# A change to a kernel

A Trainium2 kernel in raw Bass. Each change is traced through the code before it is run; then its result is given, and at the end why.

## The inputs

The reference program's inputs, by name, type and shape:

~~~text
x: float32 [128, 64, 512]
adj: float32 [64, 64]
L0_gnn_bias: float32 [512]
L1_gnn_W_lang: float32 [512, 512]
L1_gnn_W_grav: float32 [512, 512]
L1_gnn_W_V: float32 [512, 512]
L1_gnn_W_O: float32 [512, 512]
L1_gnn_gate_logit: float32 []
L1_gnn_log_sigma: float32 []
~~~

## The kernel

This version passes the check below.

~~~python
import concourse.bass as bass
from concourse import mybir
from contextlib import ExitStack
def bass_two_layer_graph_resnorm(
    nc: bass.Bass,
    x: bass.AP,
    adj: bass.AP,
    bias: bass.AP,
    w_lang: bass.AP,
    w_grav: bass.AP,
    w_v: bass.AP,
    w_o: bass.AP,
    gate_logit: bass.AP,
    log_sigma: bass.AP,
    out: bass.AP,
):
    fp32 = mybir.dt.float32
    fp32r = mybir.dt.float32r
    ALU = mybir.AluOpType
    ACT = mybir.ActivationFunctionType
    B, N, D = x.shape
    R = 128
    NP = 4
    NG = B * N // (R * NP)
    DC = D // R
    GT = NP * R
    LN_EPS = 1e-5
    EPS = 1e-8
    L, G = 0, 1
    NBLK = DC * (DC + 1) // 2
    ROW_AT = [i * DC - i * (i - 1) // 2 for i in range(DC)]
    PROJ = [(L, 3), (L, 0), (L, 2), (L, 1), (G, 3), (G, 0), (G, 2), (G, 1)] + [("u", p) for p in range(NP)]
    NPROJ = len(PROJ)
    WARM_UP = 27
    NRING = 3
    NSETUP = 2 * DC + 2 * DC
    assert NG % 2 == 0 and NPROJ % NRING == 0
    def ring_of(k):
        return (NSETUP + k) % NRING
    x_v = x.rearrange("(g p b) n f -> g (b n) p f", p=NP, b=2)
    out_v = out.rearrange("(g p b) n f -> g (b n) p f", p=NP, b=2)
    ctx = ExitStack()
    with ctx:
        def sb(name, shape, dt=fp32):
            return ctx.enter_context(nc.sbuf_tensor(name, shape, dt))
        def pb(name):
            return ctx.enter_context(nc.psum_tensor(name, [R, 512], fp32))
        def sem(name):
            return ctx.enter_context(nc.semaphore(name))
        ident = sb("ident", [R, R])
        off_diag = sb("off_diag", [R, R])
        adj_bd = sb("adj_bd", [R, R])
        mask = sb("mask", [R, R])
        mix = sb("mix", [R, R])
        mix_hi = sb("mix_hi", [R, R], fp32r)
        mix_lo = sb("mix_lo", [R, R], fp32r)
        bias_bc = sb("bias_bc", [R, D])
        gates = sb("gates", [R, 2])
        gate_e = sb("gate_e", [R, 2])
        gate_t = sb("gate_t", [R, 4])
        inv_2s2 = sb("inv_2s2", [R, 1])
        mixw = sb("mixw", [R, 4])
        pow_neg_half = sb("pow_neg_half", [R, 2])
        T_hi = [sb(f"T_hi{s}", [R, NBLK, R], fp32r) for s in (L, G)]
        T_lo = [sb(f"T_lo{s}", [R, NBLK, R], fp32r) for s in (L, G)]
        M_hi = sb("M_hi", [R, DC, D], fp32r)
        M_lo = sb("M_lo", [R, DC, D], fp32r)
        x_sb = sb("x_sb", [R, NP, D])
        x_hi = sb("x_hi", [R, NP, D], fp32r)
        x_lo = sb("x_lo", [R, NP, D], fp32r)
        h_sb = [sb(f"h_sb{i}", [R, NP, D]) for i in range(2)]
        hT_hi = [sb(f"hT_hi{i}", [R, DC, GT], fp32r) for i in range(2)]
        hT_lo = [sb(f"hT_lo{i}", [R, DC, GT], fp32r) for i in range(2)]
        yT_hi = sb("yT_hi", [R, DC, 2, GT], fp32r)
        yT_lo = sb("yT_lo", [R, DC, 2, GT], fp32r)
        u_hi = sb("u_hi", [R, NP, D], fp32r)
        u_lo = sb("u_lo", [R, NP, D], fp32r)
        P_sb = [sb(f"P_sb{q}", [R, 2, 2, R]) for q in range(2)]
        diag_scr = sb("diag_scr", [R, 4, R])
        S2 = sb("S2", [R, 2, 2, R])
        X0 = sb("X0", [R, 2, R])
        X_l = sb("X_l", [R, 2, R])
        E_g = sb("E_g", [R, 2, R])
        X_g = sb("X_g", [R, 2, R])
        K_l = sb("K_l", [R, 2, R])
        K_sb = sb("K_sb", [R, 2, R])
        KT_hi = [sb(f"KT_hi{q}", [R, 2, R], fp32r) for q in range(2)]
        KT_lo = [sb(f"KT_lo{q}", [R, 2, R], fp32r) for q in range(2)]
        sq = [sb(f"sq{q}", [R, 2, 2]) for q in range(2)]
        sq_floor = [sb(f"sq_floor{q}", [R, 2]) for q in range(2)]
        inv_norm = [sb(f"inv_norm{q}", [R, 2]) for q in range(2)]
        sq_eps = [sb(f"sq_eps{q}", [R, 2]) for q in range(2)]
        floors = [sb(f"floors{q}", [R, 4]) for q in range(2)]
        sums = sb("sums", [R, 4])
        dens = sb("dens", [R, 4])
        recs = sb("recs", [R, 4])
        coef = sb("coef", [R, 4])
        y_bn = sb("y_bn", [R, NP, 6])
        y_mv = sb("y_mv", [R, NP, 2])
        y_ve = sb("y_ve", [R, NP])
        y_nm = sb("y_nm", [R, NP])
        y_rs = sb("y_rs", [R, NP])
        y_nb = sb("y_nb", [R, NP])
        z_bn = sb("z_bn", [R, NP, 6])
        z_mv = sb("z_mv", [R, NP, 2])
        z_ve = sb("z_ve", [R, NP])
        z_nm = sb("z_nm", [R, NP])
        z_rs = sb("z_rs", [R, NP])
        z_nb = sb("z_nb", [R, NP])
        o_sb = sb("o_sb", [R, NP, D])
        w_raw = [sb("w_raw", [R, DC, D]), o_sb, h_sb[1]]
        yT_w = [t[:, :, :, :].rearrange("p a s t -> p (a s t)") for t in (yT_hi, yT_lo)]
        def half(view, k):
            return view[:, k * DC * D:(k + 1) * DC * D].rearrange("p (c d) -> p c d", c=DC)
        W_hi = [half(yT_w[0], 0), half(yT_w[0], 1), u_hi[:, :, :], hT_hi[1][:, :, :]]
        W_lo = [half(yT_w[1], 0), half(yT_w[1], 1), u_lo[:, :, :], hT_lo[1][:, :, :]]
        ring = [pb(f"ring{i}") for i in range(NRING)]
        bank_x = pb("bank_x")
        bank_k = pb("bank_k")
        bank_p = pb("bank_p")
        bank_pt = pb("bank_pt")
        bank_r = pb("bank_r")
        hT_banks = [bank_x, bank_k, bank_pt, bank_r]
        p_ps = bank_p[:, :].rearrange("r (p s c) -> r p s c", p=2, s=2)
        last_p_ps = bank_x[:, :].rearrange("r (p s c) -> r p s c", p=2, s=2)
        pt_ps = bank_pt[:, :].rearrange("r (p s c) -> r p s c", p=2, s=2)
        row_ps = bank_r[:, 0:2 * R].rearrange("r (p c) -> r p c", p=2)
        kt_ps = bank_pt[:, 0:2 * R].rearrange("r (p c) -> r p c", p=2)
        last_kt_ps = bank_p[:, 0:2 * R].rearrange("r (p c) -> r p c", p=2)
        w_loaded = [sem(f"w_loaded{i}") for i in range(4)]
        adj_zeroed = sem("adj_zeroed")
        adj_loaded = sem("adj_loaded")
        bias_loaded = sem("bias_loaded")
        gates_loaded = sem("gates_loaded")
        ident_ready = sem("ident_ready")
        pow_ready = sem("pow_ready")
        mix_steps = sem("mix_steps")
        gate_exp = sem("gate_exp")
        gate_steps = sem("gate_steps")
        w_hi_done = sem("w_hi_done")
        w_lo_done = sem("w_lo_done")
        setup_done = sem("setup_done")
        setup_hi = sem("setup_hi")
        setup_split = sem("setup_split")
        x0_loaded = [sem(f"x0_loaded{c}") for c in range(2)]
        x_loaded = sem("x_loaded")
        x0_hi_done = sem("x0_hi_done")
        x_hi_done = sem("x_hi_done")
        x_lo_done = sem("x_lo_done")
        l0_done = sem("l0_done")
        y_added = sem("y_added")
        y_counted = sem("y_counted")
        y_stats = sem("y_stats")
        y_ve_done = sem("y_ve_done")
        y_rs_done = sem("y_rs_done")
        y_scale = sem("y_scale")
        h_ready = sem("h_ready")
        hT_done = sem("hT_done")
        hT_hi_done = sem("hT_hi_done")
        hT_split = sem("hT_split")
        proj_done = sem("proj_done")
        proj_hi = sem("proj_hi")
        proj_split = sem("proj_split")
        gram_done = sem("gram_done")
        p_copied = sem("p_copied")
        sq_done = sem("sq_done")
        floor_done = sem("floor_done")
        sq_eps_done = sem("sq_eps_done")
        floors_ready = sem("floors_ready")
        shift_done = sem("shift_done")
        cols_ready = sem("cols_ready")
        pt_done = sem("pt_done")
        rows_done = sem("rows_done")
        s2_done = sem("s2_done")
        x0_done = sem("x0_done")
        xl_done = sem("xl_done")
        exp_done = sem("exp_done")
        xg_done = sem("xg_done")
        dens_done = sem("dens_done")
        recs_done = sem("recs_done")
        coef_done = sem("coef_done")
        kl_done = sem("kl_done")
        k_done = sem("k_done")
        kt_done = sem("kt_done")
        kt_hi_done = sem("kt_hi_done")
        kt_split = sem("kt_split")
        ku_done = sem("ku_done")
        z_added = sem("z_added")
        z_counted = sem("z_counted")
        z_stats = sem("z_stats")
        z_ve_done = sem("z_ve_done")
        z_rs_done = sem("z_rs_done")
        z_scale = sem("z_scale")
        o_ready = sem("o_ready")
        o_last_ready = sem("o_last_ready")
        stored = [sem(f"stored{p}") for p in range(NP)]
        block = ctx.enter_context(nc.Block())
        def p_bank(g, q):
            return last_p_ps if isinstance(g, int) and g == NG - 1 and q else p_ps
        def kt_bank(g):
            return last_kt_ps if isinstance(g, int) and g == NG - 1 else kt_ps
        def parts(hi, lo, hi2, lo2):
            return [(hi, hi2), (hi, lo2), (lo, hi2)]
        def settle(engine):
            engine.nop(nofuse=True)
        @block.sync
        def _(sp):
            sp.dma_start(x_sb[:, 0:2, :], x_v[0][:, 0:2, :]).then_inc(x0_loaded[0], 16)
            sp.wait_ge(adj_zeroed, 1)
            for b in range(2):
                s = slice(b * N, (b + 1) * N)
                sp.dma_start(adj_bd[s, s], adj).then_inc(adj_loaded, 16)
            sp.dma_start(w_raw[0][:, :, :], w_lang.rearrange("(c p) d -> p c d", p=R)).then_inc(w_loaded[0], 16)
            sp.dma_start(bias_bc[:, :], bias.partition_broadcast(R)).then_inc(bias_loaded, 16)
            sp.dma_start(x_sb[:, 2:4, :], x_v[0][:, 2:4, :]).then_inc(x0_loaded[1], 16)
            sp.dma_start(gates[:, 0:1], gate_logit.partition_broadcast(R)).then_inc(gates_loaded, 16)
            sp.dma_start(gates[:, 1:2], log_sigma.partition_broadcast(R)).then_inc(gates_loaded, 16)
            for i, w in ((1, w_grav), (2, w_v)):
                sp.dma_start(w_raw[i][:, :, :], w.rearrange("(c p) d -> p c d", p=R)).then_inc(w_loaded[i], 16)
            sp.wait_ge(w_lo_done, DC)
            sp.dma_start(w_raw[0][:, :, :], w_o.rearrange("(c p) d -> p c d", p=R)).then_inc(w_loaded[3], 16)
            sp.wait_ge(x_lo_done, NP)
            sp.dma_start(x_sb[:, :, :], x_v[1]).then_inc(x_loaded, 16)
            def load(g):
                sp.wait_ge(x_lo_done, NP * g)
                sp.dma_start(x_sb[:, :, :], x_v[g]).then_inc(x_loaded, 16)
            def store(g):
                for p in range(NP):
                    if isinstance(g, int) and g == NG - 1 and p == NP - 1:
                        sp.wait_ge(o_last_ready, 1)
                    else:
                        sp.wait_ge(o_ready, NP * g + p + 1)
                    sp.dma_start(out_v[g][:, p, :], o_sb[:, p, :]).then_inc(stored[p], 16)
            load(2)
            with sp.Fori(1, NG - 2, 1) as g:
                load(g + 2)
                store(g - 1)
            store(NG - 3)
            store(NG - 2)
            store(NG - 1)
            for p in range(NP):
                sp.wait_ge(stored[p], 16 * NG)
        @block.tensor
        def _(pe):
            def layer0(g, p):
                pe.wait_ge(x_lo_done, NP * g + p + 1)
                if p >= 2:
                    pe.wait_ge(y_added, NP * g + p - 1)
                elif p == 1 and not (isinstance(g, int) and g < 2):
                    pe.wait_ge(p_copied, 2 * g - 2)
                bank = (bank_x, bank_p)[p % 2]
                for n, (w, r) in enumerate(parts(mix_hi, mix_lo, x_hi, x_lo)):
                    last = pe.matmul(bank[:, :], w[:, :], r[:, p, :], start=n == 0, stop=n == 2)
                last.then_inc(l0_done, 1)
            def transpose_h(g, par, p):
                pe.wait_ge(h_ready, NP * g + p + 1)
                if p == 0:
                    pe.wait_ge(y_added, NP * g + 3)
                elif isinstance(g, int) and g < 2:
                    pass
                elif p == 2:
                    pe.wait_ge(kt_split, 2 * g - 2)
                else:
                    pe.wait_ge(z_added, NP * g - NP)
                for c in range(DC):
                    last = pe.transpose(hT_banks[p][:, c * R:(c + 1) * R], h_sb[par][:, p, c * R:(c + 1) * R], ident[:, :])
                last.then_inc(hT_done, 1)
            def project(g, par, k):
                kind, j = PROJ[k]
                if k == 0:
                    pe.wait_ge(hT_split, NP * g + NP)
                if isinstance(g, int) and g == 0 and k < NRING:
                    pe.wait_ge(setup_split, NSETUP - NRING + 1 + k)
                else:
                    pe.wait_ge(proj_split, NPROJ * g + k - NRING + 1)
                bank = ring[ring_of(k)]
                if kind == "u":
                    s = slice(j * R, (j + 1) * R)
                    terms = [(a[:, i, s], b[:, i, :]) for i in range(DC)
                             for a, b in parts(hT_hi[par], hT_lo[par], M_hi, M_lo)]
                else:
                    terms = [(a[:, ROW_AT[i] + j - i, :], b[:, i, :]) for i in range(j + 1)
                             for a, b in parts(T_hi[kind], T_lo[kind], hT_hi[par], hT_lo[par])]
                for n, (a, b) in enumerate(terms):
                    last = pe.matmul(bank[:, :], a, b, start=n == 0, stop=n == len(terms) - 1)
                last.then_inc(proj_done, 1)
            def gram(g, par, q):
                pe.wait_ge(proj_split, NPROJ * g + 2 * DC)
                if isinstance(g, int) and g == NG - 1:
                    if not q:
                        pe.wait_ge(p_copied, 2 * g)
                elif q:
                    pe.wait_ge(p_copied, 2 * g + q)
                else:
                    pe.wait_ge(y_added, NP * g + 2 * NP)
                for pp in range(2):
                    s = slice((2 * q + pp) * R, (2 * q + pp + 1) * R)
                    terms = [(a[:, i, s], b[:, i, :, s]) for i in range(DC)
                             for a, b in parts(hT_hi[par], hT_lo[par], yT_hi, yT_lo)]
                    for n, (a, b) in enumerate(terms):
                        last = pe.matmul(p_bank(g, q)[:, pp, :, :], a, b, start=n == 0, stop=n == len(terms) - 1)
                last.then_inc(gram_done, 1)
            def transpose_p(g, q):
                d = 2 * g + q
                pe.wait_ge(shift_done, d + 1)
                if q:
                    pe.wait_ge(s2_done, d)
                for pp in range(2):
                    for s in (L, G):
                        last = pe.transpose(pt_ps[:, pp, s, :], P_sb[q][:, pp, s, :], ident[:, :])
                last.then_inc(pt_done, 1)
                pe.wait_ge(cols_ready, d + 1)
                if q:
                    pe.wait_ge(x0_done, d)
                for pp in range(2):
                    last = pe.transpose(row_ps[:, pp, :], inv_norm[q][:, pp:pp + 1].to_broadcast([R, R]), ident[:, :])
                last.then_inc(rows_done, 1)
            def transpose_k(g, q):
                pe.wait_ge(k_done, 2 * g + q + 1)
                if not (isinstance(g, int) and g == NG - 1):
                    pe.wait_ge(s2_done, 2 * g + 2)
                if q:
                    pe.wait_ge(kt_split, 2 * g + 1)
                for pp in range(2):
                    last = pe.transpose(kt_bank(g)[:, pp, :], K_sb[:, pp, :], ident[:, :])
                last.then_inc(kt_done, 1)
            def apply_k(g, p):
                pe.wait_ge(kt_split, 2 * g + p // 2 + 1)
                pe.wait_ge(proj_split, NPROJ * g + 2 * DC + p + 1)
                if p == 1:
                    pe.wait_ge(x0_done, 2 * g + 2)
                elif p >= 2:
                    pe.wait_ge(z_added, NP * g + p - 1)
                bank = (bank_k, bank_r)[p % 2]
                for n, (a, b) in enumerate(parts(KT_hi[p // 2], KT_lo[p // 2], u_hi, u_lo)):
                    last = pe.matmul(bank[:, :], a[:, p % 2, :], b[:, p, :], start=n == 0, stop=n == 2)
                last.then_inc(ku_done, 1)
            def step(g, par, tail=True):
                project(g, par, 0)
                if tail:
                    transpose_p(g - 1, 0)
                project(g, par, 1)
                project(g, par, 2)
                project(g, par, 3)
                if tail:
                    transpose_p(g - 1, 1)
                project(g, par, 4)
                if tail:
                    transpose_k(g - 1, 0)
                project(g, par, 5)
                project(g, par, 6)
                if tail:
                    apply_k(g - 1, 0)
                    apply_k(g - 1, 1)
                project(g, par, 7)
                if tail:
                    transpose_k(g - 1, 1)
                layer0(g + 1, 0)
                layer0(g + 1, 1)
                project(g, par, 8)
                if tail:
                    apply_k(g - 1, 2)
                    apply_k(g - 1, 3)
                layer0(g + 1, 2)
                layer0(g + 1, 3)
                project(g, par, 9)
                project(g, par, 10)
                gram(g, par, 0)
                transpose_h(g + 1, 1 - par, 0)
                transpose_h(g + 1, 1 - par, 1)
                project(g, par, 11)
                transpose_h(g + 1, 1 - par, 2)
                transpose_h(g + 1, 1 - par, 3)
                gram(g, par, 1)
            at = 0
            def setup(cols, terms, split_by=None, split_before=0):
                nonlocal at
                if at >= NRING:
                    pe.wait_ge(setup_split, at - NRING + 1)
                for n, (a, b) in enumerate(terms):
                    if split_by is not None and n % 3 == 0:
                        pe.wait_ge(split_by, split_before + n // 3 + 1)
                    last = pe.matmul(ring[at % NRING][:, 0:cols], a, b, start=n == 0, stop=n == len(terms) - 1)
                last.then_inc(setup_done, 1)
                at += 1
            pe.wait_ge(ident_ready, 2)
            for _ in range(WARM_UP):
                pe.transpose(bank_r[:, 0:R], ident[:, :], ident[:, :])
            pe.wait_ge(mix_steps, 5)
            for s in (L, G):
                layer0(0, 2 * s)
                layer0(0, 2 * s + 1)
                for i in range(DC):
                    setup(D - i * R, [(a[:, e, i * R:(i + 1) * R], b[:, e, i * R:D]) for e in range(DC)
                                      for a, b in parts(W_hi[s], W_lo[s], W_hi[s], W_lo[s])],
                          w_lo_done if i == 0 else None, DC * s)
            pe.wait_ge(w_loaded[3], 16)
            for e in range(DC):
                if e == NRING:
                    transpose_h(0, 0, 0)
                pe.wait_ge(setup_split, at - NRING + 1)
                for f in range(DC):
                    last = pe.transpose(ring[at % NRING][:, f * R:(f + 1) * R],
                                        w_raw[0][:, f, e * R:(e + 1) * R], ident[:, :])
                last.then_inc(setup_done, 1)
                at += 1
            for p in range(1, NP):
                transpose_h(0, 0, p)
            pe.wait_ge(w_lo_done, 3 * DC)
            for i in range(DC):
                setup(D, [(a[:, e, i * R:(i + 1) * R], b[:, e, :]) for e in range(DC)
                          for a, b in parts(W_hi[2], W_lo[2], W_hi[3], W_lo[3])],
                      setup_split if i == 0 else None, 2 * DC)
            step(0, 0, tail=False)
            step(1, 1)
            with pe.Fori(2, NG - 2, 2) as g:
                step(g, 0)
                step(g + 1, 1)
            step(NG - 2, 0)
            g = NG - 1
            project(g, 1, 0)
            transpose_p(g - 1, 0)
            project(g, 1, 1)
            project(g, 1, 2)
            project(g, 1, 3)
            transpose_p(g - 1, 1)
            project(g, 1, 4)
            transpose_k(g - 1, 0)
            project(g, 1, 5)
            project(g, 1, 6)
            apply_k(g - 1, 0)
            transpose_k(g - 1, 1)
            apply_k(g - 1, 1)
            project(g, 1, 7)
            apply_k(g - 1, 2)
            apply_k(g - 1, 3)
            gram(g, 1, 0)
            gram(g, 1, 1)
            pe.wait_ge(kt_split, 2 * g)
            pe.wait_ge(z_added, NP * g)
            transpose_p(g, 0)
            project(g, 1, 8)
            transpose_p(g, 1)
            project(g, 1, 9)
            transpose_k(g, 0)
            project(g, 1, 10)
            apply_k(g, 0)
            transpose_k(g, 1)
            apply_k(g, 1)
            project(g, 1, 11)
            apply_k(g, 2)
            apply_k(g, 3)
        def proj_dst(k, which):
            kind, j = PROJ[k]
            if kind == "u":
                return (u_hi, u_lo)[which][:, j, :]
            return (yT_hi, yT_lo)[which][:, j, kind, :]
        @block.scalar
        def _(act):
            def copy(dst, src, scale=1.0):
                return act.activation(dst, src, ACT.Copy, scale=scale)
            def split_x(g, c):
                if c == 0:
                    act.wait_ge(x_loaded, 16 * g)
                    act.wait_ge(l0_done, NP * g)
                s = slice(2 * c, 2 * c + 2)
                copy(x_hi[:, s, :], x_sb[:, s, :]).then_inc(x_hi_done, 1)
            def split_x0(c):
                act.wait_ge(x0_loaded[c], 16)
                for p in (2 * c, 2 * c + 1):
                    copy(x_hi[:, p, :], x_sb[:, p, :]).then_inc(x0_hi_done, 1)
            def normalise_h(g, par, p):
                act.wait_ge(y_scale, 2 * g + p // 2 + 1)
                act.activation(h_sb[par][:, p, :], h_sb[par][:, p, :], ACT.Identity, scale=y_rs[:, p:p + 1],
                               bias=y_nb[:, p:p + 1]).then_inc(h_ready, 1)
            def hi_hT(g, par, p):
                act.wait_ge(hT_done, NP * g + p + 1)
                copy(hT_hi[par][:, :, p * R:(p + 1) * R],
                     hT_banks[p][:, :].rearrange("p (c r) -> p c r", c=DC)).then_inc(hT_hi_done, 1)
            def hi_proj(g, k):
                act.wait_ge(proj_done, NPROJ * g + k + 1)
                copy(proj_dst(k, 0), ring[ring_of(k)][:, :]).then_inc(proj_hi, 1)
            def copy_p(g, q):
                act.wait_ge(gram_done, 2 * g + q + 1)
                if not (isinstance(g, int) and g == 0):
                    act.wait_ge(s2_done, 2 * g + q - 1)
                copy(P_sb[q][:, :, :, :], p_bank(g, q)).then_inc(p_copied, 1)
            def exp_g(g, q):
                act.wait_ge(s2_done, 2 * g + q + 1)
                act.activation(E_g[:, :, :], S2[:, :, G, :], ACT.Exp, scale=inv_2s2[:, 0:1]).then_inc(exp_done, 1)
            def scale_l(g, q):
                act.wait_ge(coef_done, 2 * g + q + 1)
                for pp in range(2):
                    last = act.activation(K_l[:, pp, :], X_l[:, pp, :], ACT.Copy, scale=coef[:, pp:pp + 1])
                last.then_inc(kl_done, 1)
            def hi_kt(g, q):
                act.wait_ge(kt_done, 2 * g + q + 1)
                copy(KT_hi[q][:, :, :], kt_bank(g)).then_inc(kt_hi_done, 1)
            def normalise_out(g, p):
                act.wait_ge(z_scale, 2 * g + p // 2 + 1)
                act.activation(o_sb[:, p, :], o_sb[:, p, :], ACT.Identity, scale=z_rs[:, p:p + 1],
                               bias=z_nb[:, p:p + 1]).then_inc(o_ready, 1)
            def step(g, par, tail=True):
                split_x(g + 1, 0)
                split_x(g + 1, 1)
                hi_proj(g, 0)
                hi_proj(g, 1)
                if tail:
                    exp_g(g - 1, 0)
                hi_proj(g, 2)
                if tail:
                    scale_l(g - 1, 0)
                hi_proj(g, 3)
                if tail:
                    exp_g(g - 1, 1)
                hi_proj(g, 4)
                if tail:
                    hi_kt(g - 1, 0)
                    scale_l(g - 1, 1)
                hi_proj(g, 5)
                hi_proj(g, 6)
                hi_proj(g, 7)
                if tail:
                    hi_kt(g - 1, 1)
                    normalise_out(g - 1, 0)
                    normalise_out(g - 1, 1)
                hi_proj(g, 8)
                normalise_h(g + 1, 1 - par, 0)
                normalise_h(g + 1, 1 - par, 1)
                if tail:
                    normalise_out(g - 1, 2)
                hi_proj(g, 9)
                if tail:
                    normalise_out(g - 1, 3)
                hi_proj(g, 10)
                copy_p(g, 0)
                normalise_h(g + 1, 1 - par, 2)
                normalise_h(g + 1, 1 - par, 3)
                hi_hT(g + 1, 1 - par, 0)
                hi_hT(g + 1, 1 - par, 1)
                hi_proj(g, 11)
                hi_hT(g + 1, 1 - par, 2)
                hi_hT(g + 1, 1 - par, 3)
                copy_p(g, 1)
            def hi_weight(i):
                act.wait_ge(w_loaded[i], 16)
                for c in range(DC):
                    copy(W_hi[i][:, c, :], w_raw[i][:, c, :]).then_inc(w_hi_done, 1)
            def hi_row(s, i):
                at = DC * s + i
                act.wait_ge(setup_done, at + 1)
                bank = ring[at % NRING]
                last = copy(T_hi[s][:, ROW_AT[i], :], bank[:, 0:R])
                if i < DC - 1:
                    last = copy(T_hi[s][:, ROW_AT[i] + 1:ROW_AT[i] + DC - i, :],
                                bank[:, R:D - i * R].rearrange("p (b c) -> p b c", c=R), scale=2.0)
                last.then_inc(setup_hi, 1)
            split_x0(0)
            hi_weight(0)
            split_x0(1)
            act.wait_ge(gates_loaded, 32)
            act.activation(gate_e[:, 0:1], gates[:, 0:1], ACT.Exp, scale=-1.0)
            act.activation(gate_e[:, 1:2], gates[:, 1:2], ACT.Exp).then_inc(gate_exp, 1)
            hi_row(L, 0)
            hi_weight(1)
            for i in range(1, DC):
                hi_row(L, i)
            normalise_h(0, 0, 0)
            normalise_h(0, 0, 1)
            hi_weight(2)
            for i in range(DC):
                hi_row(G, i)
                if i in (1, 2):
                    normalise_h(0, 0, i + 1)
            def hi_value(dst, at):
                for i in range(DC):
                    act.wait_ge(setup_done, at + i + 1)
                    copy(dst[:, i, :], ring[(at + i) % NRING][:, :]).then_inc(setup_hi, 1)
            hi_value(W_hi[3], 2 * DC)
            for p in range(NP):
                hi_hT(0, 0, p)
            hi_value(M_hi, 3 * DC)
            step(0, 0, tail=False)
            step(1, 1)
            with act.Fori(2, NG - 2, 2) as g:
                step(g, 0)
                step(g + 1, 1)
            step(NG - 2, 0)
            g = NG - 1
            hi_proj(g, 0)
            hi_proj(g, 1)
            exp_g(g - 1, 0)
            hi_proj(g, 2)
            scale_l(g - 1, 0)
            hi_proj(g, 3)
            exp_g(g - 1, 1)
            hi_proj(g, 4)
            hi_kt(g - 1, 0)
            scale_l(g - 1, 1)
            hi_proj(g, 5)
            hi_proj(g, 6)
            hi_kt(g - 1, 1)
            hi_proj(g, 7)
            copy_p(g, 0)
            normalise_out(g - 1, 0)
            copy_p(g, 1)
            normalise_out(g - 1, 1)
            exp_g(g, 0)
            hi_proj(g, 8)
            scale_l(g, 0)
            exp_g(g, 1)
            hi_kt(g, 0)
            hi_proj(g, 9)
            scale_l(g, 1)
            hi_kt(g, 1)
            hi_proj(g, 10)
            normalise_out(g - 1, 2)
            normalise_out(g - 1, 3)
            hi_proj(g, 11)
            for p in range(NP - 1):
                normalise_out(g, p)
        @block.vector
        def _(dve):
            def add_y(g, par, q):
                duo = (2 * q, 2 * q + 1)
                for p in duo:
                    dve.wait_ge(l0_done, NP * g + p + 1)
                    dve.tensor_tensor(h_sb[par][:, p, :], (bank_x, bank_p)[p % 2][:, :], bias_bc[:, :],
                                      ALU.add).then_inc(y_added, 1)
                for p in duo:
                    dve.wait_ge(y_added, NP * g + p + 1)
                    dve.bn_stats(y_bn[:, p, :], h_sb[par][:, p, :]).then_inc(y_counted, 1)
                dve.wait_ge(y_counted, NP * g + 2 * q + 2)
                settle(dve)
                for p in duo:
                    last = dve.bn_aggr(y_mv[:, p, :], y_bn[:, p, :])
                last.then_inc(y_stats, 1)
            def lo_hT(g, par, p):
                dve.wait_ge(hT_hi_done, NP * g + p + 1)
                s = slice(p * R, (p + 1) * R)
                dve.tensor_tensor(hT_lo[par][:, :, s], hT_banks[p][:, :].rearrange("p (c r) -> p c r", c=DC),
                                  hT_hi[par][:, :, s], ALU.subtract).then_inc(hT_split, 1)
            def lo_proj(g, k):
                dve.wait_ge(proj_hi, NPROJ * g + k + 1)
                dve.tensor_tensor(proj_dst(k, 1), ring[ring_of(k)][:, :], proj_dst(k, 0),
                                  ALU.subtract).then_inc(proj_split, 1)
            def diagonals(g, q):
                dve.wait_ge(p_copied, 2 * g + q + 1)
                if q:
                    dve.wait_ge(sq_done, 2 * g + q)
                for pp in range(2):
                    for s in (L, G):
                        last = dve.tensor_tensor_reduce(
                            out=diag_scr[:, 2 * pp + s, :], in0=P_sb[q][:, pp, s, :], in1=ident[:, :], scale=1.0,
                            scalar=0.0, op0=ALU.mult, op1=ALU.add, accum_out=sq[q][:, s, pp:pp + 1])
                last.then_inc(sq_done, 1)
                dve.wait_ge(sq_done, 2 * g + q + 1)
                settle(dve)
                for pp in range(2):
                    last = dve.tensor_scalar(P_sb[q][:, pp, G, :], P_sb[q][:, pp, G, :], sq[q][:, G, pp:pp + 1], None,
                                             ALU.subtract)
                last.then_inc(shift_done, 1)
            def similarities(g, q):
                add_p(g, q)
                weigh(g, q)
            def add_p(g, q):
                d = 2 * g + q
                dve.wait_ge(pt_done, d + 1)
                dve.tensor_tensor(S2[:, :, :, :], pt_ps, P_sb[q][:, :, :, :], ALU.add).then_inc(s2_done, 1)
            def weigh(g, q):
                d = 2 * g + q
                dve.wait_ge(rows_done, d + 1)
                dve.wait_ge(s2_done, d + 1)
                dve.scalar_tensor_tensor(X0[:, :, :], S2[:, :, L, :], 0.0, row_ps, ALU.max,
                                         ALU.mult).then_inc(x0_done, 1)
                dve.wait_ge(x0_done, d + 1)
                for pp in range(2):
                    last = dve.tensor_tensor_reduce(
                        out=X_l[:, pp, :], in0=X0[:, pp, :], in1=mask[:, :], scale=1.0, scalar=0.0,
                        op0=ALU.mult, op1=ALU.add, accum_out=sums[:, pp:pp + 1])
                last.then_inc(xl_done, 1)
            def coefficients(g, q):
                d = 2 * g + q
                dve.wait_ge(exp_done, d + 1)
                for pp in range(2):
                    last = dve.scalar_tensor_tensor(X_g[:, pp, :], E_g[:, pp, :], 1.0, mask[:, :], ALU.min, ALU.mult,
                                                    accum_out=sums[:, 2 + pp:3 + pp])
                last.then_inc(xg_done, 1)
                dve.wait_ge(xg_done, d + 1)
                dve.wait_ge(xl_done, d + 1)
                dve.wait_ge(floors_ready, d + 1)
                dve.tensor_tensor(dens[:, :], sums[:, :], floors[q][:, :], ALU.max).then_inc(dens_done, 1)
                dve.wait_ge(dens_done, d + 1)
                dve.reciprocal(recs[:, :], dens[:, :]).then_inc(recs_done, 1)
                dve.wait_ge(recs_done, d + 1)
                dve.tensor_tensor(coef[:, :], recs[:, :], mixw[:, :], ALU.mult).then_inc(coef_done, 1)
            def combine(g, q):
                dve.wait_ge(coef_done, 2 * g + q + 1)
                dve.wait_ge(kl_done, 2 * g + q + 1)
                for pp in range(2):
                    last = dve.scalar_tensor_tensor(K_sb[:, pp, :], X_g[:, pp, :], coef[:, 2 + pp:3 + pp],
                                                    K_l[:, pp, :], ALU.mult, ALU.add)
                last.then_inc(k_done, 1)
            def lo_kt(g, q):
                dve.wait_ge(kt_hi_done, 2 * g + q + 1)
                dve.tensor_tensor(KT_lo[q][:, :, :], kt_bank(g), KT_hi[q][:, :, :], ALU.subtract).then_inc(kt_split, 1)
            def add_z_pair(g, par, p):
                dve.wait_ge(ku_done, NP * g + p + 1)
                if not (isinstance(g, int) and g == 0):
                    dve.wait_ge(stored[p], 16 * g)
                dve.tensor_tensor(o_sb[:, p, :], (bank_k, bank_r)[p % 2][:, :], h_sb[par][:, p, :],
                                  ALU.add).then_inc(z_added, 1)
            def count_z_pair(g, p):
                dve.wait_ge(z_added, NP * g + p + 1)
                dve.bn_stats(z_bn[:, p, :], o_sb[:, p, :]).then_inc(z_counted, 1)
            def gather_z(g, q):
                dve.wait_ge(z_counted, NP * g + 2 * q + 2)
                settle(dve)
                for p in (2 * q, 2 * q + 1):
                    last = dve.bn_aggr(z_mv[:, p, :], z_bn[:, p, :])
                last.then_inc(z_stats, 1)
            def add_z(g, par, q):
                for p in (2 * q, 2 * q + 1):
                    add_z_pair(g, par, p)
            def count_z(g, q):
                for p in (2 * q, 2 * q + 1):
                    count_z_pair(g, p)
                gather_z(g, q)
            def step(g, par, tail=True):
                if tail:
                    diagonals(g - 1, 1)
                lo_proj(g, 0)
                if tail:
                    similarities(g - 1, 0)
                lo_proj(g, 1)
                if tail:
                    coefficients(g - 1, 0)
                lo_proj(g, 2)
                if tail:
                    combine(g - 1, 0)
                lo_proj(g, 3)
                if tail:
                    similarities(g - 1, 1)
                    coefficients(g - 1, 1)
                    lo_kt(g - 1, 0)
                lo_proj(g, 4)
                if tail:
                    combine(g - 1, 1)
                lo_proj(g, 5)
                lo_proj(g, 6)
                if tail:
                    add_z(g - 1, 1 - par, 0)
                    count_z(g - 1, 0)
                lo_proj(g, 7)
                if tail:
                    lo_kt(g - 1, 1)
                add_y(g + 1, 1 - par, 0)
                lo_proj(g, 8)
                if tail:
                    add_z(g - 1, 1 - par, 1)
                    count_z(g - 1, 1)
                add_y(g + 1, 1 - par, 1)
                lo_proj(g, 9)
                lo_proj(g, 10)
                diagonals(g, 0)
                lo_hT(g + 1, 1 - par, 0)
                lo_hT(g + 1, 1 - par, 1)
                lo_proj(g, 11)
                lo_hT(g + 1, 1 - par, 2)
                lo_hT(g + 1, 1 - par, 3)
            dve.wait_ge(ident_ready, 2)
            dve.tensor_scalar(off_diag[:, :], ident[:, :], -1.0, 1.0, ALU.mult, ALU.add).then_inc(mix_steps, 1)
            dve.wait_ge(adj_loaded, 32)
            dve.tensor_tensor(mix[:, :], adj_bd[:, :], adj_bd[:, :], ALU.mult).then_inc(mix_steps, 1)
            dve.wait_ge(mix_steps, 2)
            dve.tensor_tensor(mix[:, :], mix[:, :], ident[:, :], ALU.add).then_inc(mix_steps, 1)
            dve.wait_ge(mix_steps, 3)
            dve.tensor_copy(mix_hi[:, :], mix[:, :]).then_inc(mix_steps, 1)
            dve.wait_ge(mix_steps, 4)
            dve.tensor_tensor(mix_lo[:, :], mix[:, :], mix_hi[:, :], ALU.subtract).then_inc(mix_steps, 1)
            def lo_weight(i, first, end):
                for c in range(first, end):
                    dve.wait_ge(w_hi_done, DC * i + c + 1)
                    dve.tensor_tensor(W_lo[i][:, c, :], w_raw[i][:, c, :], W_hi[i][:, c, :],
                                      ALU.subtract).then_inc(w_lo_done, 1)
            def lo_row(s, i):
                at = DC * s + i
                dve.wait_ge(setup_hi, at + 1)
                bank = ring[at % NRING]
                first = ROW_AT[i]
                last = dve.tensor_tensor(T_lo[s][:, first, :], bank[:, 0:R], T_hi[s][:, first, :], ALU.subtract)
                if i < DC - 1:
                    b = slice(first + 1, first + DC - i)
                    last = dve.scalar_tensor_tensor(
                        T_lo[s][:, b, :], bank[:, R:D - i * R].rearrange("p (b c) -> p b c", c=R), 2.0,
                        T_hi[s][:, b, :], ALU.mult, ALU.subtract)
                last.then_inc(setup_split, 1)
            def split_x0(c):
                for p in (2 * c, 2 * c + 1):
                    dve.wait_ge(x0_hi_done, p + 1)
                    dve.tensor_tensor(x_lo[:, p, :], x_sb[:, p, :], x_hi[:, p, :], ALU.subtract).then_inc(x_lo_done, 1)
            split_x0(0)
            dve.tensor_tensor(mask[:, :], adj_bd[:, :], off_diag[:, :], ALU.mult).then_inc(mix_steps, 1)
            lo_weight(0, 0, DC)
            split_x0(1)
            dve.wait_ge(bias_loaded, 16)
            add_y(0, 0, 0)
            lo_row(L, 0)
            lo_weight(1, 0, 2)
            lo_row(L, 1)
            lo_weight(1, 2, DC)
            lo_row(L, 2)
            lo_row(L, 3)
            dve.wait_ge(gate_exp, 1)
            dve.tensor_scalar(gate_t[:, 0:1], gate_e[:, 0:1], 1.0, None, ALU.add)
            dve.scalar_tensor_tensor(gate_t[:, 1:2], gate_e[:, 1:2], 2.0, gate_e[:, 1:2], ALU.mult,
                                     ALU.mult).then_inc(gate_steps, 1)
            dve.wait_ge(gate_steps, 1)
            dve.reciprocal(gate_t[:, 2:4], gate_t[:, 0:2]).then_inc(gate_steps, 1)
            dve.wait_ge(gate_steps, 2)
            dve.tensor_copy(inv_2s2[:, :], gate_t[:, 3:4])
            dve.tensor_copy(mixw[:, 0:2], gate_t[:, 2:3].to_broadcast([R, 2]))
            dve.tensor_scalar(mixw[:, 2:4], gate_t[:, 2:3].to_broadcast([R, 2]), -1.0, 1.0, ALU.mult,
                              ALU.add).then_inc(gate_steps, 1)
            dve.wait_ge(gate_steps, 3)
            add_y(0, 0, 1)
            for i in range(DC):
                lo_row(G, i)
                lo_weight(2, i, i + 1)
            def lo_value(hi, lo, at):
                for i in range(DC):
                    dve.wait_ge(setup_hi, at + i + 1)
                    dve.tensor_tensor(lo[:, i, :], ring[(at + i) % NRING][:, :], hi[:, i, :],
                                      ALU.subtract).then_inc(setup_split, 1)
            lo_value(W_hi[3], W_lo[3], 2 * DC)
            for p in range(NP):
                lo_hT(0, 0, p)
            lo_value(M_hi, M_lo, 3 * DC)
            step(0, 0, tail=False)
            step(1, 1)
            with dve.Fori(2, NG - 2, 2) as g:
                step(g, 0)
                step(g + 1, 1)
            step(NG - 2, 0)
            g = NG - 1
            diagonals(g - 1, 1)
            lo_proj(g, 0)
            similarities(g - 1, 0)
            lo_proj(g, 1)
            coefficients(g - 1, 0)
            lo_proj(g, 2)
            combine(g - 1, 0)
            lo_proj(g, 3)
            similarities(g - 1, 1)
            coefficients(g - 1, 1)
            lo_kt(g - 1, 0)
            lo_proj(g, 4)
            combine(g - 1, 1)
            lo_proj(g, 5)
            lo_proj(g, 6)
            lo_kt(g - 1, 1)
            add_z(g - 1, 0, 0)
            lo_proj(g, 7)
            add_z(g - 1, 0, 1)
            count_z(g - 1, 0)
            diagonals(g, 0)
            count_z_pair(g - 1, 2)
            add_p(g, 0)
            diagonals(g, 1)
            weigh(g, 0)
            coefficients(g, 0)
            add_p(g, 1)
            combine(g, 0)
            weigh(g, 1)
            lo_proj(g, 8)
            lo_kt(g, 0)
            coefficients(g, 1)
            lo_proj(g, 9)
            combine(g, 1)
            count_z_pair(g - 1, 3)
            gather_z(g - 1, 1)
            lo_kt(g, 1)
            lo_proj(g, 10)
            add_z(g, 1, 0)
            count_z(g, 0)
            lo_proj(g, 11)
            for p in range(2, NP):
                add_z_pair(g, 1, p)
                count_z_pair(g, p)
            gather_z(g, 1)
            dve.wait_ge(z_scale, 2 * g + 2)
            settle(dve)
            dve.tensor_scalar(o_sb[:, NP - 1, :], o_sb[:, NP - 1, :], z_rs[:, NP - 1:NP], z_nb[:, NP - 1:NP], ALU.mult,
                              ALU.add).then_inc(o_last_ready, 1)
        @block.gpsimd
        def _(pool):
            def split_x(g, p):
                pool.wait_ge(x_hi_done, 2 * g + p // 2 - 1)
                pool.tensor_tensor(x_lo[:, p, :], x_sb[:, p, :], x_hi[:, p, :], ALU.subtract).then_inc(x_lo_done, 1)
            def scale_of(stats, ve_done, rs_done, scale, mv, ve, nm, rs, nb, d, q):
                pq = slice(2 * q, 2 * q + 2)
                pool.wait_ge(stats, d + 1)
                settle(pool)
                pool.tensor_scalar(ve[:, pq], mv[:, pq, 1], LN_EPS, None, ALU.add).then_inc(ve_done, 1)
                pool.wait_ge(ve_done, d + 1)
                pool.tensor_tensor(rs[:, pq], ve[:, pq], pow_neg_half[:, :], ALU.pow).then_inc(rs_done, 1)
                pool.tensor_scalar(nm[:, pq], mv[:, pq, 0], -1.0, None, ALU.mult).then_inc(rs_done, 1)
                pool.wait_ge(rs_done, 2 * d + 2)
                pool.tensor_tensor(nb[:, pq], nm[:, pq], rs[:, pq], ALU.mult).then_inc(scale, 1)
            def scale_y(g, q):
                scale_of(y_stats, y_ve_done, y_rs_done, y_scale, y_mv, y_ve, y_nm, y_rs, y_nb, 2 * g + q, q)
            def scale_z(g, q):
                scale_of(z_stats, z_ve_done, z_rs_done, z_scale, z_mv, z_ve, z_nm, z_rs, z_nb, 2 * g + q, q)
            def columns(g, q):
                d = 2 * g + q
                pool.wait_ge(sq_done, d + 1)
                settle(pool)
                pool.tensor_scalar(sq_floor[q][:, :], sq[q][:, L, :], EPS * EPS, None, ALU.max).then_inc(floor_done, 1)
                pool.wait_ge(floor_done, d + 1)
                pool.tensor_tensor(inv_norm[q][:, :], sq_floor[q][:, :], pow_neg_half[:, :],
                                   ALU.pow).then_inc(cols_ready, 1)
                pool.tensor_scalar(sq_eps[q][:, :], sq_floor[q][:, :], 2 * EPS, None, ALU.mult).then_inc(sq_eps_done, 1)
                pool.wait_ge(cols_ready, d + 1)
                pool.wait_ge(sq_eps_done, d + 1)
                pool.tensor_tensor(floors[q][:, 0:2], sq_eps[q][:, :], inv_norm[q][:, :],
                                   ALU.mult).then_inc(floors_ready, 1)
            def step(g, tail=True):
                if tail:
                    columns(g - 1, 1)
                for p in range(NP):
                    split_x(g + 1, p)
                for q in range(2):
                    if tail:
                        scale_z(g - 1, q)
                    scale_y(g + 1, q)
                columns(g, 0)
            pool.memset(adj_bd[:, :], 0.0).then_inc(adj_zeroed, 1)
            pool.memset(ident[:, :], 0.0).then_inc(ident_ready, 1)
            pool.wait_ge(ident_ready, 1)
            pool.affine_select(out=ident[:, :], in_=ident[:, :], compare_op=ALU.not_equal, fill=1.0, base=0,
                               pattern=[[-1, R]], channel_multiplier=1).then_inc(ident_ready, 1)
            pool.memset(pow_neg_half[:, :], -0.5)
            pool.memset(floors[0][:, 2:4], EPS)
            pool.memset(floors[1][:, 2:4], EPS).then_inc(pow_ready, 1)
            pool.wait_ge(pow_ready, 1)
            for q in range(2):
                scale_y(0, q)
            step(0, tail=False)
            step(1)
            with pool.Fori(2, NG - 2, 1) as g:
                step(g)
            step(NG - 2)
            g = NG - 1
            columns(g - 1, 1)
            scale_z(g - 1, 0)
            columns(g, 0)
            columns(g, 1)
            scale_z(g - 1, 1)
            for q in range(2):
                scale_z(g, q)
_INS = ['x', 'adj', 'L0_gnn_bias', 'L1_gnn_W_lang', 'L1_gnn_W_grav', 'L1_gnn_W_V', 'L1_gnn_W_O', 'L1_gnn_gate_logit',
        'L1_gnn_log_sigma']
_OUTS = [((128, 64, 512), 'float32')]
def kernel(**inputs):
    import numpy as _np
    import concourse.bacc as _bacc
    from concourse import mybir as _mybir
    from concourse.bass_utils import run_bass_kernel_spmd as _run
    nc = _bacc.Bacc("TRN2", target_bir_lowering=False, num_devices=1)
    arrays, args = {}, []
    for name in _INS:
        a = _np.ascontiguousarray(inputs[name])
        arrays[f"in_{name}_dram"] = a
        args.append(nc.dram_tensor(f"in_{name}_dram", a.shape, _mybir.dt.from_np(a.dtype), kind="ExternalInput").ap())
    for i, (shape, dtype) in enumerate(_OUTS):
        dt = _mybir.dt.from_np(_np.dtype(dtype))
        args.append(nc.dram_tensor(f"out_{i}_dram", shape, dt, kind="ExternalOutput").ap())
    bass_two_layer_graph_resnorm(nc, *args)
    r = _run(nc, [arrays], core_ids=[0])
    got = tuple(r.results[0][f"out_{i}_dram"] for i in range(len(_OUTS)))
    return got[0]
~~~

## The check

Each version is built for the chip and then run in the instruction-level simulator with its race detector on. The run must end, and the outputs must be finite and agree with the reference within bounds. A version can fail by a data race, a semaphore race, a deadlock, NaN or inf, wrong values, a read of memory that it has not written, or a refusal by the build. The simulator fills memory that was never written with NaN and refuses most reads of bytes that still belong to an earlier tile. The race detector takes semaphore waits and drains, with what follows from them, as order. Queue order serves between TensorE's matmuls and transposes, except in the row-tile case below; on another engine it does not order a compute instruction's write after an earlier compute instruction's read, whatever the distance. It also counts as data races, when nothing orders them, two engines on one PSUM bank and 32-partition quadrant, reads included; two matmuls from different row tiles of one tiling mode into one bank and quadrant; and two Pool instructions in which different Q7 cores both read or both write the same 16 partitions, the cores being counted from each operand's start partition. A wait on an engine's compute instruction covers its earlier compute instructions. Most reads of SBUF or PSUM bytes last written under another tensor's name are refused, padding included.

## Change 1, to the kernel above

~~~diff
--- before.py
+++ after.py
@@ -197,6 +197,8 @@
         block = ctx.enter_context(nc.Block())
         def p_bank(g, q):
             return last_p_ps if isinstance(g, int) and g == NG - 1 and q else p_ps
+        def out_rows(g):
+            return x_sb if isinstance(g, int) and g == NG - 1 else o_sb
         def kt_bank(g):
             return last_kt_ps if isinstance(g, int) and g == NG - 1 else kt_ps
         def parts(hi, lo, hi2, lo2):
@@ -230,7 +232,7 @@
                         sp.wait_ge(o_last_ready, 1)
                     else:
                         sp.wait_ge(o_ready, NP * g + p + 1)
-                    sp.dma_start(out_v[g][:, p, :], o_sb[:, p, :]).then_inc(stored[p], 16)
+                    sp.dma_start(out_v[g][:, p, :], out_rows(g)[:, p, :]).then_inc(stored[p], 16)
             load(2)
             with sp.Fori(1, NG - 2, 1) as g:
                 load(g + 2)
@@ -445,8 +447,8 @@
             transpose_k(g, 0)
             project(g, 1, 10)
             apply_k(g, 0)
+            apply_k(g, 1)
             transpose_k(g, 1)
-            apply_k(g, 1)
             project(g, 1, 11)
             apply_k(g, 2)
             apply_k(g, 3)
@@ -498,7 +500,7 @@
                 copy(KT_hi[q][:, :, :], kt_bank(g)).then_inc(kt_hi_done, 1)
             def normalise_out(g, p):
                 act.wait_ge(z_scale, 2 * g + p // 2 + 1)
-                act.activation(o_sb[:, p, :], o_sb[:, p, :], ACT.Identity, scale=z_rs[:, p:p + 1],
+                act.activation(out_rows(g)[:, p, :], out_rows(g)[:, p, :], ACT.Identity, scale=z_rs[:, p:p + 1],
                                bias=z_nb[:, p:p + 1]).then_inc(o_ready, 1)
             def step(g, par, tail=True):
                 split_x(g + 1, 0)
@@ -614,9 +616,9 @@
             scale_l(g, 1)
             hi_kt(g, 1)
             hi_proj(g, 10)
+            hi_proj(g, 11)
             normalise_out(g - 1, 2)
             normalise_out(g - 1, 3)
-            hi_proj(g, 11)
             for p in range(NP - 1):
                 normalise_out(g, p)
         @block.vector
@@ -706,13 +708,13 @@
                 dve.tensor_tensor(KT_lo[q][:, :, :], kt_bank(g), KT_hi[q][:, :, :], ALU.subtract).then_inc(kt_split, 1)
             def add_z_pair(g, par, p):
                 dve.wait_ge(ku_done, NP * g + p + 1)
-                if not (isinstance(g, int) and g == 0):
+                if not (isinstance(g, int) and g in (0, NG - 1)):
                     dve.wait_ge(stored[p], 16 * g)
-                dve.tensor_tensor(o_sb[:, p, :], (bank_k, bank_r)[p % 2][:, :], h_sb[par][:, p, :],
+                dve.tensor_tensor(out_rows(g)[:, p, :], (bank_k, bank_r)[p % 2][:, :], h_sb[par][:, p, :],
                                   ALU.add).then_inc(z_added, 1)
             def count_z_pair(g, p):
                 dve.wait_ge(z_added, NP * g + p + 1)
-                dve.bn_stats(z_bn[:, p, :], o_sb[:, p, :]).then_inc(z_counted, 1)
+                dve.bn_stats(z_bn[:, p, :], out_rows(g)[:, p, :]).then_inc(z_counted, 1)
             def gather_z(g, q):
                 dve.wait_ge(z_counted, NP * g + 2 * q + 2)
                 settle(dve)
@@ -890,7 +892,8 @@
             gather_z(g, 1)
             dve.wait_ge(z_scale, 2 * g + 2)
             settle(dve)
-            dve.tensor_scalar(o_sb[:, NP - 1, :], o_sb[:, NP - 1, :], z_rs[:, NP - 1:NP], z_nb[:, NP - 1:NP], ALU.mult,
+            last_rows = out_rows(g)[:, NP - 1, :]
+            dve.tensor_scalar(last_rows, last_rows, z_rs[:, NP - 1:NP], z_nb[:, NP - 1:NP], ALU.mult,
                               ALU.add).then_inc(o_last_ready, 1)
         @block.gpsimd
         def _(pool):
~~~

### Trace

1. The diff, hunk by hunk, with B=128, N=64, D=512, so NG=16, DC=4, NPROJ=12 and last group g=15.
 - `out_rows(g)` is new: `x_sb` for int g=15, otherwise `o_sb`.
 - SP `store`: the source becomes `out_rows(g)`; it touches `o_ready` and `stored[p]`.
 - PE tail: `apply_k(g, 1)` moves ahead of `transpose_k(g, 1)`; banks bank_r and bank_p, semaphores `ku_done` and `kt_done`.
 - ACT `normalise_out`: the operand becomes `out_rows(g)`; it reads `z_rs`, `z_nb`.
 - ACT tail: `hi_proj(g, 11)` moves ahead of `normalise_out(g - 1, 2)` and `normalise_out(g - 1, 3)`.
 - DVE `add_z_pair`: the wait on `stored[p]` is dropped for g=15 and the output goes to `x_sb`. `count_z_pair` reads `out_rows(g)`.
 - DVE last `tensor_scalar`: in place on `x_sb[:, 3, :]`.

2. Operands. `x_sb` is `[R, NP, D]` fp32, the same as `o_sb`. In a Fori g is not an int, so `out_rows` gives `o_sb`. The helper is called with literal NG-1 only in the tails. No space is added, and every new operand is a legal SBUF fp32 operand.

3. Is `x_sb` free when group 15 writes it? The last load is `load(g + 2)` at g=13, group 15. Its readers are ACT `split_x(15, c)` and Pool `split_x(15, p)`. DVE waits `ku_done` ≥ 60+p+1. PE issued that matmul after `layer0(15, p)`, which waited `x_lo_done` ≥ 60+p+1. Pool itself waited `x_hi_done` before reading, which covers the ACT read and, through `x_loaded`, the load. No later load exists. Closed for all four p.

4. Stores. Group 15 p=0 waits `o_ready` ≥ 61, and ACT increments are still in the order 14/0..3, 15/0..2. p=3 waits `o_last_ready`. Each store reads rows that were completed first. Can two stores in flight confuse `stored[p]`? Store 14 and store 15 of one p may now overlap. The remaining waits are DVE's `stored[p]` ≥ 16·g up to g=14 (224) and SP's final 16·16=256. At the DVE wait for 224 only stores 0..13 can have been issued, since store 14 needs rows that DVE writes after that wait. The wait for 256 needs every increment. No ambiguity.

5. PE swap: can it deadlock? `apply_k(15, 1)` waits `kt_split` ≥ 31, `proj_split` ≥ 180+10=190 and `x0_done` ≥ 32. On DVE, `lo_kt(g, 0)`, `weigh(g, 1)` and `lo_proj(g, 9)` all precede `lo_kt(g, 1)`, the first DVE item that needs `transpose_k(15, 1)`. On ACT `hi_proj(g, 9)` precedes `hi_kt(g, 1)`. So the wait is met without the moved transpose. `project(g, 11)` waits `proj_split` ≥ 189, also earlier. No cycle. Banks: bank_r was read by `weigh(15, 1)`, covered by `x0_done` ≥ 32, and by `add_z_pair(14, 3)`, covered by `pe.wait_ge(z_added, NP * g)`. Closed.

6. ACT swap: `hi_proj(g, 11)` waits `proj_done` ≥ 192, and PE reaches `project(15, 11)` needing only `kt_split`, `k_done` and `proj_split` values already traced. It needs nothing from `normalise_out(14, 2)`. No deadlock. `u_hi[:, 3]` was last read by `apply_k(14, 3)`, earlier on PE than the project whose `proj_done` ACT waits for. Closed.

7. The removed wait: `dve.wait_ge(stored[p], 16 * g)` also proved that `normalise_out(g-1, p)` had finished, since SP stored only after `o_ready`. What else did this order? The statistics buffers `z_bn`, `z_mv`, `z_rs`, `z_nb` are single and reused by each group. Each needs a new order for g=15.

8. `z_bn`: DVE `gather_z(14, 1)` reads columns 2,3; `count_z_pair(15, 2)` writes column 2. Before the write DVE waits `z_added` ≥ 63, incremented by a DVE instruction after that gather, and a wait covers earlier instructions. Closed.

9. `z_rs`/`z_nb`, columns 0:2. Readers: ACT `normalise_out(14, 0)` and `(14, 1)`. Writer: Pool `scale_z(15, 0)`, after `z_stats` ≥ 31. Both readers precede `hi_kt(g, 0)` on ACT; `kt_hi_done` leads to `lo_kt`, `kt_split`, `apply_k(15, 0)`, `ku_done`, `add_z`, `z_stats`. Ordered, still without `stored`.

10. `z_rs`/`z_nb`, columns 2:4. Readers: ACT `normalise_out(14, 2)` and `(14, 3)`, with `scale=z_rs[:, p:p + 1]`, `bias=z_nb[:, p:p + 1]`. Writer: Pool `scale_z(15, 1)`, with `pool.tensor_tensor(rs[:, pq], ...)` and the write of `nb[:, pq]`. Pool waits `z_stats` ≥ 32, from `gather_z(15, 1)`. Backwards: `z_counted` ≥ 64, `z_added` up to 64, `ku_done` ≥ 64, `apply_k(15, 3)`, which needs `kt_split` ≥ 32 and `proj_split` ≥ 192. The latter comes from `lo_proj(15, 11)` after `proj_hi` ≥ 192, which is ACT `hi_proj(g, 11)`. Does that cover the readers? In the old order it stood after both `normalise_out(14, 2)` and `(14, 3)`. Now it stands in front of them, so the last ACT instruction anyone on this chain waits for is ahead of both reads. `o_ready` is waited for by SP alone, and `stored` after 14 only by SP's closing loop. Nothing orders Pool's write after ACT's reads.

11. The same loss in `z_mv[:, 2:4]`: Pool `scale_z(14, 1)` reads `mv[:, pq, 1]` and `mv[:, pq, 0]`; DVE `gather_z(15, 1)` writes them with `bn_aggr`. The order used to run through `z_scale`, `normalise_out(14, 2)` and `stored[2]`, or through the later `hi_proj(g, 11)`. DVE's last wait on Pool before this gather is `floors_ready` ≥ 32, from `columns(g, 1)`, which is ahead of `scale_z(g - 1, 1)` on Pool. ACT's waits for `z_scale` ≥ 30 reach it, but those are for `scale_z(14, 0)`. Unordered too.

12. Pool's own temporaries: `scale_z(15, 1)` writes `z_ve[:, 2:4]` after `scale_z(14, 1)` read it; the waits inside `scale_z(15, 0)` on `rs_done` cover the older instructions. Closed.

13. Weighing. The move to `x_sb`, the PE swap and the stores hold. The dropped `stored` wait together with the earlier `hi_proj(g, 11)` leaves `z_rs`, `z_nb` and `z_mv` columns 2:4 shared between engines with no order in the last group. That absence of order is there on every schedule, whereas wrong values would need an unlucky timing. The forecast is a data race, met first on `z_mv` or on `z_rs`.

Verdict before the run: it fails with a data race (chance of passing: 4 in 100).

### Result

The version failed with a data race.

~~~text
RaceCondition: Single-core race (core 0)
WRITE(z_mv) without proper synchronization with prior op READ(z_mv) which is Pool instruction #444, but this WRITE is only synchronized with Pool instructions through #443.
Prior Instruction I-4150 :  PL TensorScalarPtr out=[dt.float32@z_ve_set+2:[[4, 128], [1, 2]]] in=[dt.float32@z_mv_set+5:[[8, 128], [2, 2]], 0.00001] op0=AluOpType.add reverse0=False op1=AluOpType.bypass reverse1=False apply_transpose=False is_tensor_scalar_addr=False is_scalar_tensor_tensor=False is_tensor_tensor_scan=False negate_second_output=False  update:S[z_ve_done]++1
Current Instruction I-3828 : DVE BNStatsAggregate out=[dt.float32@z_mv_set+4:[[8, 128], [1, 2]]] in=[dt.float32@z_bn_set+12:[[24, 128], [1, 6]]] 
~~~

## Trying a fix

Step 11 found this. Pool #444, I-4150, is the `ve` op of `scale_z(14, 1)`; DVE's wait reaches only #443, and I-3828 is `gather_z(15, 1)`'s first `bn_aggr`. One `o_ready` wait before that gather supplies the order, covering step 10's `z_rs` and `z_nb` too.

~~~diff
--- before.py
+++ after.py
@@ -890,4 +890,5 @@
                 add_z_pair(g, 1, p)
                 count_z_pair(g, p)
+            dve.wait_ge(o_ready, NP * g)
             gather_z(g, 1)
             dve.wait_ge(z_scale, 2 * g + 2)
~~~

`o_ready` reaches 60 at `normalise_out(14, 3)`, after ACT waited `z_scale` ≥ 30, so Pool's `z_mv` reads and ACT's `z_rs` and `z_nb` reads precede the gather; `z_stats` ≥ 32 carries this to Pool. No cycle: those ACT items need only `gather_z(14, 1)` and `project(15, 11)`, both reached earlier. Later `o_ready` increments follow the counted ones on ACT. The remaining risk is another race hidden by the first, judged small. Chance of passing: 91 in 100.

The patched version passed the check.

The run confirms that nothing else fails the check; the patched version was not run on a chip. It cures the fault: DVE's last gather really waits now, giving up its overlap with group 14's last two `normalise_out`. No line of the change is undone.

"need only `gather_z(14, 1)` and `project(15, 11)`" is false: `scale_z(14, 1)` follows `columns(15, 1)` on Pool, and ACT passes `hi_kt(g, 1)` first. DVE feeds both before the gather.

## Why change 1 failed

The rule, that a write must be ordered by waits or drains after another engine's earlier read of the same bytes, is in the check and the message. Before the change, DVE's wait on `stored[p]` for 240 and ACT's later `hi_proj(g, 11)` each supplied that order. The Trainium skill's big-picture page calls unsynchronised concurrent access a real hazard, so a chip has it too: group 14 could be scaled with group 15's statistics (not run).

The trace in hindsight. The forecast was right. Step 11 decided it, with the reported buffer and columns, and step 10 found the removed ACT path.

Step 11 is false in "ACT's waits for `z_scale` ≥ 30 reach it, but those are for `scale_z(14, 0)`". The wait is 2·14+0+1=29 for `scale_z(14, 0)`, and 30 is `scale_z(14, 1)`. The ≥ 30 waits fail to help because they now follow `hi_proj(g, 11)`.

Step 6 is false in "needing only `kt_split`, `k_done` and `proj_split`": `apply_k(g, 1)` ahead of that project also waits `x0_done` ≥ 32, and `transpose_p` waits `shift_done` and `cols_ready`. No cycle follows.

The result settles step 11. The pair of step 10 is not in the message; the patched version orders it by the same `o_ready` wait.

To carry over. When a wait is dropped because the data that it guarded moved to another buffer, list every other buffer whose accesses this wait also ordered, and retrace each path against any instruction moved in the same change.
